# A change to a kernel

A Trainium2 kernel in Tile for eight cores. Each change is traced through the code before it is run; then its result is given, and at the end why.

## The inputs

From the reference program:

~~~python
kernel_name = 'mk_hybrid_d1_jaxref_r8_6f90a3'
~~~

The reference program's inputs, by name, type and shape, before any split over the cores:

~~~text
L0_attn_a_x: bfloat16 [4, 1024, 128]
L0_attn_a_w_attn: bfloat16 [256, 128]
L0_attn_a_b_attn: bfloat16 [256]
L0_attn_a_w_k2: bfloat16 [128, 128]
L0_attn_a_b_k2: bfloat16 [128]
L0_attn_a_w_proj: bfloat16 [128, 128]
L0_attn_a_b_proj: bfloat16 [128]
L0_attn_b_W_in: bfloat16 [128, 512]
L0_attn_b_conv_w: bfloat16 [256, 1, 4]
L0_attn_b_conv_b: bfloat16 [256]
L0_attn_b_W_x: bfloat16 [256, 96]
L0_attn_b_W_dt: bfloat16 [64, 256]
L0_attn_b_b_dt: bfloat16 [256]
L0_attn_b_A_log: bfloat16 [256, 16]
L0_attn_b_D: bfloat16 [256]
L0_attn_b_W_out: bfloat16 [256, 128]
L0_ffn_sw1: bfloat16 [128, 256]
L0_ffn_sw2: bfloat16 [128, 256]
L0_ffn_sw3: bfloat16 [256, 128]
L0_ffn_ew1: bfloat16 [8, 128, 256]
L0_ffn_ew2: bfloat16 [8, 128, 256]
L0_ffn_ew3: bfloat16 [8, 256, 128]
L0_ffn_rw: bfloat16 [128, 8]
L0_ffn_rb: bfloat16 [8]
~~~

## The kernel

This version passes the check below. Parts that the changes do not touch are left out, as marked.

~~~python
import contextlib
import numpy as np
from concourse import mybir, bass
from concourse.libnrt import PhysicalAddress
from concourse.kernels.custom_comms.operand import DstId, remote_transfer
from concourse.kernels.custom_comms.subchip_allgather import plan
A = mybir.ActivationFunctionType
O = mybir.AluOpType
BF, HF, F32, U32 = mybir.dt.bfloat16, mybir.dt.float16, mybir.dt.float32, mybir.dt.uint32
T, D = 1024, 128
LS = [256, 512, 256]
NCH = len(LS)
ST = [sum(LS[:c]) for c in range(NCH)]
# ... lines 14 to 26 left out
def kernel(tc, ins, outs):
    nc = tc.nc
    V, S, G, PE = nc.vector, nc.scalar, nc.gpsimd, nc.tensor
    i_ = lambda n: ins["L0_" + n]
    k = K()
    with contextlib.ExitStack() as st:
# ... lines 33 to 35 left out
        def sb(name, shape, dt=HF, bufs=1):
            return P.tile(shape, dt, tag=name, name=name, bufs=bufs)
# ... lines 38 to 41 left out
        def pv():
            return pt_("pv", 1)
        def ab(dt=F32):
            return pt_("ab", 2, [128, 512] if dt == F32 else [128, 1024], dt)
        def acc():
            return pt_("acc", 1)
# ... lines 48 to 51 left out
        def silu_table():
            if k.table != "silu":
                S.preload_act_table_set("silu_and_others")
                k.table = "silu"
# ... lines 56 to 60 left out
        cc = st.enter_context(tc.collective(
            replica_groups=[list(range(8))],
            shared_outs=[t[:] for t in yfull + xm + yrec + every], sems=4 * NCH))
# ... lines 64 to 83 left out
        blk = (ii[:, None] // 32 == ii[None] // 32) & (ii[:, None] % 32 < 8) & (ii[None] % 32 < 8)
# ... lines 85 to 124 left out
        yar = sb("yar", [128, 8, 8, 32])
        eau = sb("eau", [128, 8, 8, 32])
# ... lines 127 to 177 left out
        blockm = tab[:, 128:256]
# ... lines 179 to 182 left out
        idh = th[:, 0:128]
# ... lines 184 to 194 left out
        def weights():
            V.tensor_copy(selb[:], sel)
            ps = sc()
            for m in range(3):
                PE.matmul(ps[:, m // 2, (m % 2) * 256:(m % 2) * 256 + 256], lhsT=wnat[:, m, :], rhs=selb[:], start=True, stop=True)
            S.copy(wpad[:, 0:2, :].rearrange("p a b -> p (a b)"), ps[:, 0, :])
            S.copy(wpad[:, 2, :], ps[:, 1, 0:256])
        bcol = sb("bcol", [128, 2, 3], F32)
        bt = sb("bt", [128, 2], F32)
        def biases():
            ps = ab()
            for g in range(2):
                PE.matmul(ps[:, 3 * g:3 * g + 3], lhsT=selb[:, g * 128:(g + 1) * 128], rhs=bnat[:], start=(g == 0), stop=(g == 1))
            V.tensor_copy(bcol[:], ps[:, 0:6].rearrange("p (g m) -> p g m", g=2))
            V.tensor_scalar(bcol[:, :, 1], bcol[:, :, 1], row8, None, op0=O.add)
            V.tensor_scalar(bt[:], bcol[:, :, 2], 0.01 * SC, None, op0=O.mult)
# ... lines 211 to 214 left out
        def bound1():
            V.tensor_tensor(sq[:], wnat[:, 0:2, :], wnat[:, 0:2, :], op=O.mult)
            V.tensor_reduce(nr_[:], sq[:], axis=mybir.AxisListType.X, op=O.add)
            G.tensor_tensor(nr_[:], nr_[:], half[:], op=O.pow)
        def bound2():
# ... lines 220 to 224 left out
            V.scalar_tensor_tensor(nr_[:], nr_[:], 11.32, ba_[:], op0=O.mult, op1=O.add)
            V.tensor_tensor(pr_[:], nr_[:, 0:1], nr_[:, 1:2], op=O.mult)
            ps = ab()
# ... lines 228 to 231 left out
        def flag():
            k.flag = nc.values_load(k.fl[0:1, 0:1], engines=(mybir.EngineType.PE, mybir.EngineType.DVE), min_val=0, max_val=1)
        def true_max(cs):
            with tc.If(k.flag > 0):
                nm = sb("nm", [128, 8, 32], HF)
                mrow = sb("mrow", [128, 8], F32)
                V.memset(nm[:], 0.0)
                for t in range(ST[cs[0]] // 128, (ST[cs[-1]] + LS[cs[-1]]) // 128):
                    ts = slice(t * 128, t * 128 + 128)
                    for h in range(8):
                        g, j = h // 4, h % 4
                        rows = slice(32 * j, 32 * j + 8)
                        ps = sc()
                        pf = ps[:].rearrange("p a b -> p (a b)")
                        for o in range(0, (t + 1) * 128, 512):
                            w = min(512, (t + 1) * 128 - o)
                            PE.matmul(pf[:, o:o + w], lhsT=qT[rows, g, ts], rhs=kT[rows, g, o:o + w], start=True, stop=True, tile_position=(32 * j, 0))
                        V.scalar_tensor_tensor(pf[:, ts], strict, -1e30, pf[:, ts], op0=O.mult, op1=O.add)
                        V.tensor_reduce(mrow[:, h:h + 1], pf[:, 0:(t + 1) * 128], axis=mybir.AxisListType.X, op=O.max)
                    V.tensor_scalar(nm[:, :, 8], mrow[:], -1.0, None, op0=O.mult)
                    pt = ab(HF)
                    for g in range(2):
                        PE.transpose(pt[:, g * 128:(g + 1) * 128], nm[:, 4 * g:4 * g + 4, :].rearrange("p j i -> p (j i)"), idh)
                    V.tensor_tensor(qT[:, :, ts], qT[:, :, ts], pt[:, 0:256].rearrange("p (g t) -> p g t", g=2), op=O.add)
        xn = sb("xn", [128, 8, D])
        xnT = sb("xnT", [128, T + 1])
        qT = sb("qT", [128, 2, T])
        kT = sb("kT", [128, 2, T])
        qaT = sb("qaT", [128, 2, T])
        kaT = sb("kaT", [128, 2, T])
        katok = sb("katok", [128, 8, 256])
        vsh = sb("vsh", [128, 8, 64])
        k.S = None
# ... lines 265 to 267 left out
        def xstats(lo, hi):
            a, b = lo // 128, hi // 128
            for t in range(a, b):
                V.bn_stats(xst[:, t, :], xt[:, t, :])
            for t in range(a, b):
                V.bn_aggr(xmv[:, t, :], xst[:, t, :])
            rstd(xmv[:, a:b], xve[:, a:b], b - a)
        def xapply(lo, hi):
            a, n = lo // 128, (hi - lo) // 128
            ps = ab(HF)
            for t in range(a, a + n):
                V.tensor_scalar(xn[:, t, :], xt[:, t, :], xmv[:, t, 0:1], xve[:, t:t + 1], op0=O.subtract, op1=O.mult)
            for t in range(n):
                PE.transpose(ps[:, t * 128:(t + 1) * 128], xn[:, a + t, :], idh)
            V.tensor_copy(xnT[:, lo:hi], ps[:, 0:hi - lo])
        def qk(lo, hi):
            w = hi - lo
            for g in range(2):
                gs = slice(g * 128, g * 128 + 128)
                p1 = ab()
                PE.matmul(p1[:, 0:w], lhsT=wpad[:, 0, gs], rhs=xnT[:, lo:hi], start=True, stop=True)
                V.tensor_scalar(qT[:, g, lo:hi], p1[:, 0:w], bcol[:, g, 0:1], None, op0=O.add)
                p1 = ab()
                PE.matmul(p1[:, 0:w], lhsT=wpad[:, 1, gs], rhs=xnT[:, lo:hi], start=True, stop=True)
                S.activation(kT[:, g, lo:hi], p1[:, 0:w], A.Identity, bias=bcol[:, g, 1:2])
        def vproj(lo, hi):
            ps = ab()
            a, n = lo // 128, (hi - lo) // 128
            for t in range(n):
                PE.matmul(ps[:, t * 64:(t + 1) * 64], lhsT=xnT[:, lo + t * 128:lo + t * 128 + 128], rhs=vsel[:], start=(t == 0), stop=(t == n - 1))
            V.tensor_copy(vaug[:, a:a + n, :, 0:8], ps[:, 0:n * 64].rearrange("p (t h i) -> p t h i", t=n, h=8))
        def qaka(lo, hi):
            w = hi - lo
            for g in range(2):
                gs = slice(g * 128, g * 128 + 128)
                V.scalar_tensor_tensor(qaT[:, g, lo:hi], qT[:, g, lo:hi], 0.02, qT[:, g, lo:hi], op0=O.mult, op1=O.min)
                p2 = ab()
                PE.matmul(p2[:, 0:w], lhsT=wpad[:, 2, gs], rhs=xnT[:, lo:hi], start=True, stop=True)
                S.activation(kaT[:, g, lo:hi], p2[:, 0:w], A.Tanh, bias=bt[:, g:g + 1], scale=0.01 * SC)
                V.tensor_scalar(kaT[:, g, lo:hi], kaT[:, g, lo:hi], 0.5 * SC, 0.5 * SC, op0=O.mult, op1=O.add)
        def vshift(ts):
            ps = ab()
            for t in ts:
                o = t * 128 + 1
                PE.matmul(ps[:, (t - ts[0]) * 64:(t - ts[0] + 1) * 64], lhsT=xnT[:, o:o + 128], rhs=vsel[:], start=(t == ts[0]), stop=(t == ts[-1]))
            n = len(ts)
            V.tensor_copy(vsh[:, ts[0]:ts[0] + n, :], ps[:, 0:n * 64].rearrange("p (t f) -> p t f", t=n))
        def katoks(lo, hi):
            a, n = lo // 128, (hi - lo) // 128
            for g in range(2):
                ps = ab(HF)
                for t in range(n):
                    PE.transpose(ps[:, t * 128:(t + 1) * 128], kaT[:, g, lo + t * 128:lo + t * 128 + 128], idh)
                V.tensor_copy(katok[:, a:a + n, g * 128:(g + 1) * 128], ps[:, 0:n * 128].rearrange("p (t f) -> p t f", t=n))
        class Attn:
            def __init__(self, c):
                self.c, self.kb0, self.L, self.s0 = c, ST[c] // 128, LS[c], ST[c]
                kb0 = self.kb0
                if LS[c] == 512:
# ... lines 327 to 329 left out
                self.work = [(g, pk) for g in range(2) for pk in packs]
                self.i = 0
                self.pend = []
                self.y = [None, None]
                self.done = [False, False]
            def score(self):
                c, L, s0 = self.c, self.L, self.s0
                g, pk = self.work[self.i]
                self.i += 1
                off, segs = 0, []
                for kb, dq in pk:
                    segs.append((kb, dq, off, L - 128 * dq))
                    off += L - 128 * dq
                pts = []
                for jp in range(2):
                    s_ = sc()
                    pt = sb("pt", [128, 2, 512], BF, 4)
# ... lines 347 to 353 stand in the diff
                    for kb, dq, o, w in segs:
                        if kb >= self.kb0:
                            G.affine_select(out=pt[:, :, o:o + 128], in_=pt[:, :, o:o + 128], pattern=[[0, 2], [1, 128]],
                                            compare_op=O.is_ge, fill=0.0, base=0, channel_multiplier=-1)
                    pts.append(pt)
                self.pend.append((g, pts, segs))
            def pvmm(self):
                g, pts, segs = self.pend.pop(0)
                first = self.y[g] is None
                if first:
                    self.y[g] = pv()
                last = self.kb0 + 2 if self.L == 512 else self.kb0 + 1
                for kb, dq, o, w in segs:
                    for j in range(4):
                        PE.matmul(self.y[g][32 * j:32 * j + 32, 128 * dq:self.L], lhsT=vaug[:, kb, 4 * g + j, :], rhs=pts[j // 2][:, j % 2, o:o + w],
                                  start=first, stop=(kb == last), tile_position=(0, 32 * j))
                    first = False
                if segs[-1][0] == last:
                    self.finish(g)
            def step(self, n=1):
                if k.table == "silu":
                    exp_table()
                for _ in range(n):
                    if self.i < len(self.work):
                        self.score()
                        if len(self.pend) > 1:
# ... lines 380 to 385 stand in the diff
                V.tensor_copy(ysb[:, 0:L], self.y[g][:, 0:L])
                ytp = ab()
                for t in range(n):
                    PE.transpose(ytp[:, t * 128:(t + 1) * 128], ysb[:, t * 128:(t + 1) * 128], idf)
                rec = sb("rec", [128, 4, 4], F32, 2)
                yt4 = ytp[:, 0:L].rearrange("p (t j i) -> p t j i", t=n, j=4)
                V.reciprocal(rec[:, 0:n], yt4[:, :, :, 8])
                tsl = slice(kb0, kb0 + n)
# ... lines 394 to 449 stand in the diff
        wpp = sb("wpp", [128, 4, 128], BF)
        bprh = sb("bprh", [1, D], BF)
        fl_ = lambda t: t[:].rearrange("p t d -> p (t d)")
        def proj(c):
            n = LS[c] // 256
            cc.wait_inc(cc.sems[c], 16, acquire=[yfull[c][:]], expected_ns=2500)
            ps = ab()
            for t in range(n):
                o = ps[:, t * 128:(t + 1) * 128]
                PE.matmul(o, lhsT=ones[:, 0:128], rhs=bprh[:], start=(t == 0), stop=False)
                for s in range(2):
# ... lines 461 to 497 stand in the diff
                for t in range(n):
                    o = lg[:, t * 8:t * 8 + 8]
                    PE.matmul(o, lhsT=self.xT[:, t * 128:(t + 1) * 128], rhs=rw[:], start=(t == 0), stop=False)
                    PE.matmul(o, lhsT=ones[:, 0:128], rhs=rb[:], start=False, stop=(t == n - 1))
                lgs, mx, mi, mf, gd, gw, g1, g2 = [sb(nm, [128, 2, w], dt, 2) for nm, w, dt in (
                    ("lgs", 8, F32), ("mx", 8, F32), ("mi", 8, U32), ("mf", 2, F32), ("gd", 1, F32), ("gw", 2, F32), ("g1", 8, F32), ("g2", 8, F32))]
                gt = self.gt = sb("gt", [128, 2, 8], HF, 2)
# ... lines 505 to 522 stand in the diff
                per = 512 // (2 * N)
                es = list(es)
                if self.big:
                    per *= 2
                for i in range(0, len(es), per):
                    blk = es[i:i + per]
                    w = 2 * N * len(blk)
                    s_ = sc() if self.big else ab()
                    sf = s_[:].rearrange("p a b -> p (a b)") if self.big else s_[:]
                    for q, e in enumerate(blk):
# ... lines 533 to 548 stand in the diff
                da = acc()
                pend = []
                per = 512 // N
                def down():
                    e, hh = pend.pop(0)
                    for h in range(2):
                        for t in range(n):
                            PE.matmul(da[:, t * 128:(t + 1) * 128], lhsT=hh[:, h * N + t * 128:h * N + (t + 1) * 128], rhs=w3[:, e, h, :],
                                      start=(e == 8 and h == 0 and t == 0), stop=(e == 7 and h == 1 and t == n - 1))
                def gate(e0):
                    s_ = ab()
                    for e in range(per):
                        for t in range(n):
                            o = e * N + t * 128
                            PE.matmul(s_[:, o:o + 128], lhsT=gt[:, t, e0 + e:e0 + e + 1].to_broadcast([128, 128]), rhs=idh,
                                      start=(o == 0), stop=(o == 384))
                    V.tensor_tensor(xg[:, e0:e0 + per, 0:N], s_[:].rearrange("p (b c) -> p b c", b=per), xT[:, 0:N].unsqueeze(1).to_broadcast([128, per, N]), op=O.mult)
                todo = list(range(0, 8, per))
                for e in EXP:
                    xr = xT[:, 0:N] if e == 8 else xg[:, e, 0:N]
                    s_ = ab()
                    for h in range(2):
                        PE.matmul(s_[:, h * N:(h + 1) * N], lhsT=w2[:, e, h * 128:(h + 1) * 128], rhs=xr, start=True, stop=True)
                    hh = sb("hh", [128, 512], HF, 3)
                    V.tensor_tensor(hh[:, 0:2 * N], self.sl[:, e, 0:2 * N], s_[:, 0:2 * N], op=O.mult)
                    pend.append((e, hh))
                    if e == 8:
                        gate(todo.pop(0))
                        if todo:
                            gate(todo.pop(0))
                    elif todo and e % 2 == 0:
# ... lines 580 to 587 stand in the diff
        tl2 = lambda c: [(x3[c][:, t, :], x4[c][:, t, :]) for t in range(LS[c] // 256)]
        wk = sb("wk", [128, 2, 4, D])
        cbf = sb("cbf", [128, 2], F32)
        na = sb("na", [128, 16], F32)
        dd = sb("dd", [128, 128])
        dcf = sb("dcf", [128, 1], F32)
        k.h = None
        def late_consts():
            V.tensor_copy(idb[:], idh)
            wpz = sb("wpz", [128, 4, 4, 32], BF)
            G.memset(wpz[:], 0.0)
            G.tensor_copy(wpz[:, :, :, 0:8], wpn[:].rearrange("p (s j i) -> p s j i", s=4, j=4))
            ps = ab(BF)
            for s in range(4):
                PE.transpose(ps[:, s * 128:(s + 1) * 128], wpz[:, s].rearrange("p j i -> p (j i)"), idb[:])
            V.tensor_copy(wpp[:].rearrange("p s d -> p (s d)"), ps[:, 0:512])
            bpr2 = sb("bpr2", [1, D], F32)
            G.tensor_scalar(bpr2[:], bpr[:], 2.0, None, op0=O.mult)
            G.tensor_copy(bprh[:], bpr2[:])
        def late_consts2():
            G.memset(xm[0][:, 0:4], 0.0)
            S.activation(na[:], alog[:], A.Exp)
            G.tensor_scalar(na[:], na[:], -1.0, None, op0=O.mult)
            for o in range(2):
                for q in range(4):
                    G.tensor_tensor(wk[:, o, q, :], winx[:, o, :], cwb[:, o, :, q], op=O.mult)
            G.tensor_copy(cbf[:], cb[:])
            G.tensor_copy(dcf[:], dcol[:])
# ... lines 616 to 622 stand in the diff
                self.c, self.L = c, LS[c]
            def head(self):
                c, L = self.c, self.L
                cc.wait_inc(cc.sems[NCH + c], 16, acquire=[xm[c][:]], expected_ns=2500)
                silu_table()
                xc = self.xc = sb("xc", [128, 2, 512], HF, 2)
                for o in range(2):
                    s_ = ab()
# ... lines 631 to 636 stand in the diff
                S.activation(self.zs[:, 0:L], zp[:, 0:L], A.Silu)
                if c + 1 < NCH:
                    V.tensor_copy(xm[c + 1][:, 0:4], xm[c][:, L:L + 4])
# ... lines 640 to 645 stand in the diff
                nc.sync.dma_start(out=scr[:, :], in_=xds[64:96, 0:L])
                self.bcs = []
                for q in range(4):
                    bc = sb("bc", [128, 2, 4, 512], HF, 2)
# ... lines 650 to 657 stand in the diff
                t1 = sb("t1", [128, 512], F32)
                self.delta = delta = sb("delta", [128, 512], F32, 2)
                exp_table()
# ... lines 661 to 705 stand in the diff
                ym = sb("ym", [128, 512], HF, 2)
                V.tensor_tensor(ym[:, 0:L], self.yp[:, 0:L], self.zs[:, 0:L], op=O.mult)
                send(2 * NCH + c, lambda d: ym[:, d * (L // 2):(d + 1) * (L // 2)], lambda s: yrec[c][:, s])
        def mamba_out(c):
            n = LS[c] // 256
            cc.wait_inc(cc.sems[2 * NCH + c], 16, acquire=[yrec[c][:]], expected_ns=2500)
            ps = ab()
            for t in range(n):
                for s in range(2):
                    PE.matmul(ps[:, t * 128:(t + 1) * 128], lhsT=yrec[c][:, s, t * 128:(t + 1) * 128], rhs=wo[:, s, :], start=(t == 0 and s == 0), stop=(t == n - 1 and s == 1))
            V.tensor_tensor(fl_(x3[c]), ps[:, 0:n * 128], fl_(x2[c]), op=O.add)
        def bcast(c):
            cc.remote_dma_broadcast_einops(every[c][:], fl_(x4[c]), remote_sem=cc.sems[3 * NCH + c], repeat="R p f -> S p R f")
        def store(c):
            n = LS[c] // 256
            cc.wait_inc(cc.sems[3 * NCH + c], 16, acquire=[every[c][:]], expected_ns=3000)
            ev = every[c][:].rearrange("p (b r) (t d) -> p b r t d", b=4, t=n)
            ov = outs[0][:, ST[c]:ST[c] + LS[c], :].rearrange("b (r t p) d -> p b r t d", r=2, t=n)
# ... lines 724 to 829 stand in the diff
~~~

## The check

Each version is built for the chip and then run in the instruction-level simulator with its race detector on. The run must end, and the outputs must be finite and agree with the reference within bounds. A version can fail by a data race, a semaphore race, a deadlock, NaN or inf, wrong values, a read of memory that it has not written, or a refusal by the build. The simulator fills memory that was never written with NaN and refuses most reads of bytes that still belong to an earlier tile. Tile gives a tile its slot at its first write; tiles of one tag take their slots in the order in which the code first writes them, while other ready work may be reordered; a deadlock over slots is found when the kernel is built.

## Change 1, to the kernel above

~~~diff
--- before.py
+++ after.py
@@ -347,7 +347,7 @@
                     for kb, dq, o, w in segs:
                         for jj in range(2):
                             j = 2 * jp + jj
-                            rows = slice(32 * j, 32 * j + 9)
+                            rows = slice(32 * j, 32 * j + 32)
                             PE.matmul(s_[:, jj, o:o + w], lhsT=kT[rows, g, kb * 128:kb * 128 + 128],
                                       rhs=qT[rows, g, s0 + 128 * dq:s0 + L], start=True, stop=True, tile_position=(32 * j, 0))
                     S.activation(pt[:, :, 0:off], s_[:, :, 0:off], A.Exp, scale=SC)
@@ -380,6 +380,10 @@
                             self.pvmm()
                     elif self.pend:
                         self.pvmm()
+            def gen(self):
+                while self.i < len(self.work) or self.pend:
+                    self.step(1)
+                    yield
             def finish(self, g):
                 kb0, L, n = self.kb0, self.L, self.L // 128
                 ysb = sb("ysb", [128, 512], F32, 2)
@@ -394,56 +398,61 @@
                 V.tensor_tensor(yar[:, tsl, 4 * g:4 * g + 4, 0:8], yt4[:, :, :, 0:8], rec[:, 0:n].unsqueeze(3).to_broadcast([128, n, 4, 8]), op=O.mult)
                 V.tensor_tensor(eau[:, tsl, 4 * g:4 * g + 4, 0:8], vsh[:, tsl].rearrange("p t (h i) -> p t h i", h=8)[:, :, 4 * g:4 * g + 4],
                                 yar[:, tsl, 4 * g:4 * g + 4, 0:8], op=O.subtract)
-        def ma_scores(t0):
-            ma = sb("w4", [128, 4, 512], HF, 4)[:].rearrange("p j (a q) -> p j a q", q=128)
-            for jp in range(2):
+        def ma_gen(c):
+            LO = LS[c] // 2
+            ysend = sb(f"ysend{c}", [128, 2, 2, LO], HF, 1)
+            mas = {}
+            def scores(tp, jp):
+                if jp == 0:
+                    mas[tp] = sb("w4", [128, 4, 512], HF, 4)[:].rearrange("p j (a q) -> p j a q", q=128)
                 s_ = sc()
                 for tt in range(2):
-                    ts = slice((t0 + tt) * 128, (t0 + tt) * 128 + 128)
+                    t = ST[c] // 128 + 2 * tp + tt
+                    ts = slice(t * 128, t * 128 + 128)
                     for g in range(2):
                         for jj in range(2):
                             rows = slice(32 * (2 * jp + jj), 32 * (2 * jp + jj) + 8)
                             PE.matmul(s_[:, jj, tt * 256 + g * 128:tt * 256 + g * 128 + 128], lhsT=kaT[rows, g, ts], rhs=qaT[rows, g, ts],
                                       start=True, stop=True, tile_position=(rows.start, 0))
-                V.tensor_tensor(ma[:, 2 * jp:2 * jp + 2].rearrange("p j a q -> p (j a) q"), s_[:].rearrange("p j (a q) -> p (j a) q", q=128),
+                V.tensor_tensor(mas[tp][:, 2 * jp:2 * jp + 2].rearrange("p j a q -> p (j a) q"), s_[:].rearrange("p j (a q) -> p (j a) q", q=128),
                                 strict.unsqueeze(1).to_broadcast([128, 8, 128]), op=O.mult)
-            return ma
-        def ma_out(c, tp, ma, ysend):
-            yT = acc()
-            LO = LS[c] // 2
-            for tt in range(2):
-                t = ST[c] // 128 + 2 * tp + tt
-                ts = slice(t * 128, t * 128 + 128)
-                sn = None
-                if t < 7:
-                    sp = ab()
+            for tp in range(LS[c] // 256):
+                scores(tp, 0)
+                yield
+                scores(tp, 1)
+                yield
+                yT = acc()
+                ma = mas[tp]
+                for tt in range(2):
+                    t = ST[c] // 128 + 2 * tp + tt
+                    ts = slice(t * 128, t * 128 + 128)
+                    sn = None
+                    if t < 7:
+                        sp = ab()
+                        for g in range(2):
+                            so = sp[:, g * 128:g * 128 + 128]
+                            PE.matmul(so, lhsT=katok[:, t, g * 128:g * 128 + 128], rhs=eau[:, t, 4 * g:4 * g + 4, :].rearrange("p j i -> p (j i)"), start=(g == 0), stop=(g == 1 and k.S is None))
+                            if k.S is not None:
+                                PE.matmul(so, lhsT=idh, rhs=k.S[:, g, :], start=False, stop=(g == 1))
+                        sn = sb("Sst", [128, 2, 128], HF, 3)
+                        V.tensor_tensor(sn[:], sp[:, 0:256].rearrange("p (g f) -> p g f", g=2), blockm.unsqueeze(1).to_broadcast([128, 2, 128]), op=O.mult)
                     for g in range(2):
-                        so = sp[:, g * 128:g * 128 + 128]
-                        PE.matmul(so, lhsT=katok[:, t, g * 128:g * 128 + 128], rhs=eau[:, t, 4 * g:4 * g + 4, :].rearrange("p j i -> p (j i)"), start=(g == 0), stop=(g == 1 and k.S is None))
-                        if k.S is not None:
-                            PE.matmul(so, lhsT=idh, rhs=k.S[:, g, :], start=False, stop=(g == 1))
-                    sn = sb("Sst", [128, 2, 128], HF, 3)
-                    V.tensor_tensor(sn[:], sp[:, 0:256].rearrange("p (g f) -> p g f", g=2), blockm.unsqueeze(1).to_broadcast([128, 2, 128]), op=O.mult)
-                for g in range(2):
-                    yo = yT[:, g * 256 + tt * 128:g * 256 + tt * 128 + 128]
-                    PE.matmul(yo, lhsT=yar[:, t, 4 * g:4 * g + 4, :].rearrange("p j i -> p (j i)"), rhs=idh, start=(tt == 0 and g == 0), stop=False)
+                        yo = yT[:, g * 256 + tt * 128:g * 256 + tt * 128 + 128]
+                        PE.matmul(yo, lhsT=yar[:, t, 4 * g:4 * g + 4, :].rearrange("p j i -> p (j i)"), rhs=idh, start=(tt == 0 and g == 0), stop=False)
+                        for j in range(4):
+                            PE.matmul(yo[32 * j:32 * j + 32], lhsT=eau[:, t, 4 * g + j, :], rhs=ma[:, j, tt * 2 + g, :], start=False, stop=(tt == 1 and g == 1 and t == 0), tile_position=(0, 32 * j))
                     if k.S is not None:
-                        PE.matmul(yo, lhsT=k.S[:, g, :], rhs=qaT[:, g, ts], start=False, stop=False)
-                    for j in range(4):
-                        PE.matmul(yo[32 * j:32 * j + 32], lhsT=eau[:, t, 4 * g + j, :], rhs=ma[:, j, tt * 2 + g, :], start=False, stop=(tt == 1 and g == 1), tile_position=(0, 32 * j))
-                if sn is not None:
-                    k.S = sn
-            if LO == 128:
-                for h in range(2):
-                    V.tensor_copy(ysend[:, h], yT[:].rearrange("p (g h t) -> p h g t", g=2, h=2)[:, h])
-            else:
-                V.tensor_copy(ysend[:, tp], yT[:].rearrange("p (g t) -> p g t", g=2))
-        def ma_all(c, mid=None):
-            ysend = sb(f"ysend{c}", [128, 2, 2, LS[c] // 2], HF, 1)
-            for tp in range(LS[c] // 256):
-                ma_out(c, tp, ma_scores(ST[c] // 128 + 2 * tp), ysend)
-                if mid:
-                    mid()
+                        for g in range(2):
+                            yo = yT[:, g * 256 + tt * 128:g * 256 + tt * 128 + 128]
+                            PE.matmul(yo, lhsT=k.S[:, g, :], rhs=qaT[:, g, ts], start=False, stop=(tt == 1 and g == 1))
+                    if sn is not None:
+                        k.S = sn
+                    yield
+                if LO == 128:
+                    V.tensor_copy(ysend[:].rearrange("p h g t -> p g h t"), yT[:].rearrange("p (g h t) -> p g h t", g=2, h=2))
+                else:
+                    V.tensor_copy(ysend[:, tp], yT[:].rearrange("p (g t) -> p g t", g=2))
+                yield
             send(c, lambda d: ysend[:, d], lambda s: yfull[c][:, s])
         x1, x2, x3 = [[sb(f"x{i}_{c}", [128, LS[c] // 256, D], F32) for c in range(NCH)] for i in (1, 2, 3)]
         x4 = [sb(f"x4_{c}", [128, LS[c] // 256, D], BF) for c in range(NCH)]
@@ -461,37 +470,37 @@
                     for g in range(2):
                         PE.matmul(o, lhsT=yfull[c][:, s, g, t * 128:(t + 1) * 128], rhs=wpp[:, 2 * s + g, :], start=False, stop=(t == n - 1 and s == 1 and g == 1))
             V.tensor_tensor(fl_(x1[c]), ps[:, 0:n * 128], fl_(xo[c]), op=O.add)
-        def normT(tiles, name):
+        def normT(tiles, xT):
             n = len(tiles)
             xf = sb("xf", [128, 2, D], HF, 2)
-            stt = sb("stt", [128, 8, 6], F32, 3)
-            mv = sb("mv", [128, 8, 2], F32, 3)
-            ve = sb("ve", [128, 8], F32, 3)
+            stt = sb("stt", [128, 2, 6], F32, 3)
+            mv = sb("mv", [128, 2, 2], F32, 3)
+            ve = sb("ve", [128, 2], F32, 3)
             for t, x_ in enumerate(tiles):
                 V.bn_stats(stt[:, t, :], x_)
             for t in range(n):
                 V.bn_aggr(mv[:, t, :], stt[:, t, :])
             rstd(mv, ve, n)
+            yield
             for t, x_ in enumerate(tiles):
                 V.tensor_scalar(xf[:, t, :], x_, mv[:, t, 0:1], ve[:, t:t + 1], op0=O.subtract, op1=O.mult)
             ps = ab(HF)
             for t in range(n):
                 PE.transpose(ps[:, t * 128:(t + 1) * 128], xf[:, t, :], idh)
-            xT = sb(name, [128, 256], HF, 2)
+            yield
             V.tensor_copy(xT[:, 0:n * 128], ps[:, 0:n * 128])
-            return xT
         EXP = [8] + list(range(8))
         class FFN:
             def __init__(self, tiles, big=False):
                 self.tiles, self.n, self.N, self.big = tiles, len(tiles), 128 * len(tiles), big
-                self.xT = normT([t[0] for t in tiles], "xT")
+                self.xT = sb("xT", [128, 256], HF, 2)
+            def gen(self):
+                yield from normT([t[0] for t in self.tiles], self.xT)
                 self.sl = sb("sl", [128, 9, 512], HF, 1)
-            def run(self):
-                self.a([8])
-                self.gates()
-                self.a(range(0, 4))
-                self.a(range(4, 8))
-                self.b()
+                yield from self.a([8])
+                yield from self.gates()
+                yield from self.a(range(2, 8))
+                yield from self.b()
             def gates(self):
                 n = self.n
                 lg = ab()
@@ -505,18 +514,24 @@
                 V.tensor_copy(lgs[:, 0:n], lg[:, 0:n * 8].rearrange("p (t e) -> p t e", t=n))
                 for t in range(n):
                     V.max(mx[:, t, :], lgs[:, t, :])
+                V.tensor_tensor(gd[:, 0:n], mx[:, 0:n, 0:1], mx[:, 0:n, 1:2], op=O.subtract)
+                self.a1(range(0, 2))
+                silu_table()
+                S.activation(gd[:, 0:n], gd[:, 0:n], A.Tanh, scale=0.5)
                 for t in range(n):
                     V.max_index(mi[:, t, :], mx[:, t, :], lgs[:, t, :])
-                V.tensor_tensor(gd[:, 0:n], mx[:, 0:n, 0:1], mx[:, 0:n, 1:2], op=O.subtract)
                 V.tensor_copy(mf[:, 0:n], mi[:, 0:n, 0:2])
-                silu_table()
-                S.activation(gd[:, 0:n], gd[:, 0:n], A.Tanh, scale=0.5)
+                yield
                 V.tensor_scalar(gw[:, 0:n, 0:1], gd[:, 0:n], 0.5, 0.5, op0=O.mult, op1=O.add)
                 V.tensor_scalar(gw[:, 0:n, 1:2], gd[:, 0:n], -0.5, 0.5, op0=O.mult, op1=O.add)
                 for t in range(n):
                     V.tensor_scalar(g1[:, t, :], iota8, mf[:, t, 0:1], gw[:, t, 0:1], op0=O.is_equal, op1=O.mult)
                     V.tensor_scalar(g2[:, t, :], iota8, mf[:, t, 1:2], gw[:, t, 1:2], op0=O.is_equal, op1=O.mult)
                 V.tensor_tensor(gt[:, 0:n], g1[:, 0:n], g2[:, 0:n], op=O.add)
+                yield
+            def a1(self, es):
+                for _ in self.a(es):
+                    pass
             def a(self, es):
                 silu_table()
                 N = self.N
@@ -533,16 +548,12 @@
                         for h in range(2):
                             o = (2 * q + h) * N
                             PE.matmul(sf[:, o:o + N], lhsT=w1[:, e, h * 128:(h + 1) * 128], rhs=self.xT[:, 0:N], start=True, stop=True)
-                    if blk[0] == 8:
-                        so = self.sl[:, 8, 0:w]
-                    elif N == 256:
+                    if N == 256 or blk[0] == 8:
                         so = self.sl[:].rearrange("p a b -> p (a b)")[:, blk[0] * 512:blk[0] * 512 + w]
+                        S.activation(so, sf[:, 0:w], A.Silu)
                     else:
-                        so = self.sl[:, blk[0]:blk[0] + len(blk), 0:256]
-                        sf = sf[:, 0:w].rearrange("p (a b) -> p a b", a=len(blk))
-                        S.activation(so, sf, A.Silu)
-                        continue
-                    S.activation(so, sf[:, 0:w], A.Silu)
+                        S.activation(self.sl[:, blk[0]:blk[0] + len(blk), 0:256], sf[:, 0:w].rearrange("p (a b) -> p a b", a=len(blk)), A.Silu)
+                    yield
             def b(self):
                 N, n, xT, gt = self.N, self.n, self.xT, self.gt
                 xg = sb("xg", [128, 8, 256], HF, 1)
@@ -580,8 +591,10 @@
                         gate(todo.pop(0))
                     if len(pend) > 1:
                         down()
+                    yield
                 while pend:
                     down()
+                yield
                 for t, (xi, xo_) in enumerate(self.tiles):
                     V.tensor_tensor(xo_, da[:, t * 128:(t + 1) * 128], xi, op=O.add)
         tl1 = lambda c: [(x1[c][:, t, :], x2[c][:, t, :]) for t in range(LS[c] // 256)]
@@ -616,7 +629,8 @@
             G.tensor_scalar(dd[:], idf, dcf[:, 0:1], None, op0=O.mult)
         def mamba_in(c):
             LO = LS[c] // 2
-            xT = normT([x2[c][:, t, :] for t in range(LO // 128)], "xT2")
+            xT = sb("xT2", [128, 256], HF, 2)
+            yield from normT([x2[c][:, t, :] for t in range(LO // 128)], xT)
             send(NCH + c, lambda d: xT[:, 0:LO], lambda s: xm[c][:, 4 + s * LO:4 + (s + 1) * LO])
         class Mamba:
             def __init__(self, c):
@@ -631,6 +645,7 @@
                     for q in range(4):
                         PE.matmul(s_[:, 0:L], lhsT=wk[:, o, q, :], rhs=xm[c][:, 1 + q:1 + q + L], start=(q == 0), stop=(q == 3))
                     S.activation(xc[:, o, 0:L], s_[:, 0:L], A.Silu, bias=cbf[:, o:o + 1])
+                    yield
                 zp = ab()
                 PE.matmul(zp[:, 0:L], lhsT=winz[:], rhs=xm[c][:, 4:4 + L], start=True, stop=True)
                 self.zs = sb("zs", [128, 512], HF, 2)
@@ -640,6 +655,7 @@
                 xd = ab()
                 for o in range(2):
                     PE.matmul(xd[0:96, 0:L], lhsT=wx[:, o, :], rhs=xc[:, o, 0:L], start=(o == 0), stop=(o == 1))
+                yield
                 xds = self.xds = sb("xds", [96, 512], HF, 2)
                 V.tensor_copy(xds[:, 0:L], xd[0:96, 0:L])
                 scr = DR.tile([32, L], HF, tag=f"scr{c}", name=f"scr{c}")
@@ -650,8 +666,6 @@
                     for w in range(2):
                         nc.sync.dma_start(out=bc[:, w, :, 0:L], in_=scr[16 * w + 4 * q:16 * w + 4 * q + 4, :].unsqueeze(0).to_broadcast([128, 4, L]))
                     self.bcs.append(bc)
-            def softplus(self):
-                xc, xds, L = self.xc, self.xds, self.L
                 dl = ab()
                 PE.matmul(dl[:, 0:L], lhsT=bdt[:], rhs=ones[:, 0:L], start=True, stop=False)
                 PE.matmul(dl[:, 0:L], lhsT=wdt[:], rhs=xds[0:64, 0:L], start=False, stop=True)
@@ -661,45 +675,60 @@
                 S.activation(t1[:, 0:L], dl[:, 0:L], A.Abs)
                 S.activation(t1[:, 0:L], t1[:, 0:L], A.Exp, scale=-1.0)
                 S.activation(t1[:, 0:L], t1[:, 0:L], A.Ln, bias=1.0)
+                yield
                 V.scalar_tensor_tensor(delta[:, 0:L], dl[:, 0:L], 0.0, t1[:, 0:L], op0=O.max, op1=O.add)
                 self.u = sb("u", [128, 512], HF, 2)
                 V.tensor_tensor(self.u[:, 0:L], delta[:, 0:L], xc[:, 0, 0:L], op=O.mult)
                 self.hn = sb("hn", [128, 16], HF, 2)
-                self.yp, self.hcs, self.dAs = None, [], []
-            def decay(self, qs=range(4)):
+                self.yp, self.hcs, self.dAs, self.bbs = None, [], [], []
+            def decay(self, q):
                 exp_table()
                 L = self.L
                 per = 512 // L
-                for q in qs:
-                    if q % per == 0:
-                        w4 = sb("w4", [128, 4, 512], HF, 4)[:].rearrange("p a b -> p (a b)")[:, 0:4 * per * L].rearrange("p (a b) -> p a b", b=L)
-                    dA = w4[:, q % per * 4:q % per * 4 + 4]
-                    for n in range(4):
-                        S.activation(dA[:, n, 0:L], self.delta[:, 0:L], A.Exp, scale=na[:, 4 * q + n:4 * q + n + 1])
-                    self.dAs.append(dA)
-            def quad(self, q):
+                if q % per == 0:
+                    self.w4 = sb("w4", [128, 4, 512], HF, 4)[:].rearrange("p a b -> p (a b)")[:, 0:4 * per * L].rearrange("p (a b) -> p a b", b=L)
+                dA = self.w4[:, q % per * 4:q % per * 4 + 4]
+                for n in range(4):
+                    S.activation(dA[:, n], self.delta[:, 0:L], A.Exp, scale=na[:, 4 * q + n:4 * q + n + 1])
+                self.dAs.append(dA)
+            def drive(self, q):
                 L, bc = self.L, self.bcs[q]
-                dA, bb = self.dAs[q], sb("bb", [128, 4, 512], HF, 2)
-                hc = hs = sb("hs", [128, 4, 512], HF, 4)
+                bb = sb("bb", [128, 4, 512], HF, 2)
                 w = 512 // L
                 for n in range(0, 4, w):
                     G.tensor_tensor(bb[:, n:n + w, 0:L], bc[:, 0, n:n + w, 0:L], self.u[:, 0:L].unsqueeze(1).to_broadcast([128, w, L]), op=O.mult)
-                for n in range(4):
-                    V.tensor_tensor_scan(hs[:, n, 0:L], dA[:, n, 0:L], bb[:, n, 0:L], 0.0 if k.h is None else k.h[:, 4 * q + n:4 * q + n + 1], O.mult, O.add)
-                V.tensor_copy(self.hn[:, 4 * q:4 * q + 4], hs[:, :, L - 1])
-                for n in range(0, 2, w):
-                    G.tensor_tensor(hc[:, n:n + w, 0:L], hs[:, n:n + w, 0:L], bc[:, 1, n:n + w, 0:L], op=O.mult)
-                V.tensor_tensor(hc[:, 2:4, 0:L], hs[:, 2:4, 0:L], bc[:, 1, 2:4, 0:L], op=O.mult)
-                self.hcs.append(hc)
+                self.bbs.append(bb)
+            def scans(self):
+                L = self.L
+                w = 512 // L
+                self.drive(0)
+                for q in range(4):
+                    if q < 3:
+                        self.drive(q + 1)
+                    hs, bc = sb("hs", [128, 4, 512], HF, 4), self.bcs[q]
+                    for n in range(4):
+                        V.tensor_tensor_scan(hs[:, n, 0:L], self.dAs[q][:, n], self.bbs[q][:, n, 0:L], 0.0 if k.h is None else k.h[:, 4 * q + n:4 * q + n + 1], O.mult, O.add)
+                        yield
+                    V.tensor_copy(self.hn[:, 4 * q:4 * q + 4], hs[:, :, L - 1])
+                    last = q == 3
+                    if not last:
+                        for n in range(0, 2, w):
+                            G.tensor_tensor(hs[:, n:n + w, 0:L], hs[:, n:n + w, 0:L], bc[:, 1, n:n + w, 0:L], op=O.mult)
+                    n0 = 0 if last else 2
+                    V.tensor_tensor(hs[:, n0:4, 0:L], hs[:, n0:4, 0:L], bc[:, 1, n0:4, 0:L], op=O.mult)
+                    self.hcs.append(hs)
+                    if self.c > 0 and q > 0:
+                        self.ysum(q - 1)
+                    yield
             def ysum(self, q):
                 L = self.L
                 if self.yp is None:
-                    self.yp = acc()
+                    self.yp = pv() if self.c > 0 else acc()
                     PE.matmul(self.yp[:, 0:L], lhsT=dd[:], rhs=self.xc[:, 0, 0:L], start=True, stop=False)
                 for n in range(4):
                     PE.matmul(self.yp[:, 0:L], lhsT=idh, rhs=self.hcs[q][:, n, 0:L], start=False, stop=(q == 3 and n == 3))
             def tail(self):
-                for q in range(4):
+                for q in range(4) if self.c == 0 else [3]:
                     self.ysum(q)
                 k.h = self.hn
                 c, L = self.c, self.L
@@ -724,106 +753,128 @@
             for r_ in range(2):
                 for t in range(n):
                     (nc.sync if r_ else nc.scalar).dma_start(out=ov[:, :, r_, t], in_=ev[:, :, r_, t])
+        def along(main, *side, n=None):
+            while n is None or n > 0:
+                if next(main, k) is k:
+                    return
+                for g, m in side:
+                    take(g, m)
+                n = None if n is None else n - 1
+        def take(g, n):
+            for _ in range(n):
+                next(g, k)
         R = [(0, 256), (256, 768), (768, 1024)]
         ET = mybir.EngineType
-        with tc.manual_schedule(engines={ET.Activation}):
-            with tc.manual_schedule(engines={ET.DVE, ET.PE, ET.Pool}):
-                G.memset(xnT[:, T:T + 1], 0.0)
-                xstats(*R[0])
-                weights()
-                xapply(*R[0])
-                bound1()
-                biases()
-                bound2()
-                qk(*R[0])
-                flag()
-                xstats(256, 1024)
-                AT = [Attn(c) for c in range(NCH)]
-                M = [Mamba(c) for c in range(NCH)]
-                true_max([0])
-                AT[0].score()
-                xapply(*R[1])
-                vproj(*R[0])
-                AT[0].score()
-                vshift([0, 1])
-                qaka(*R[0])
-                xapply(*R[2])
-                AT[0].pvmm()
-                katoks(*R[0])
-                AT[0].pvmm()
-                qk(*R[1])
-                qk(*R[2])
-                true_max([1, 2])
-            AT[1].step(1)
+        with tc.manual_schedule(engines={ET.Activation, ET.DVE, ET.PE, ET.Pool}):
+            G.memset(xnT[:, T:T + 1], 0.0)
+            xstats(*R[0])
+            weights()
+            xapply(*R[0])
+            bound1()
+            biases()
+            bound2()
+            qk(*R[0])
+            flag()
+            xstats(256, 1024)
+            AT = [Attn(c) for c in range(NCH)]
+            M = [Mamba(c) for c in range(NCH)]
+            true_max([0])
+            AT[0].score()
+            xapply(*R[1])
+            vproj(*R[0])
+            AT[0].score()
+            qaka(*R[0])
+            vshift([0, 1])
+            AT[0].pvmm()
+            qk(*R[1])
+            katoks(*R[0])
+            AT[0].pvmm()
+            xapply(*R[2])
+            qk(*R[2])
+            true_max([1, 2])
+            a1, a2 = AT[1].gen(), AT[2].gen()
+            take(a1, 1)
+            late_consts()
             vproj(*R[1])
-            late_consts()
-            ma_all(0, lambda: AT[1].step(2))
-            with tc.high_priority(offset=300):
-                proj(0)
-                f = FFN(tl1(0))
+            m0 = ma_gen(0)
+            take(m0, 1)
+            take(a1, 1)
+            along(m0, (a1, 1), n=3)
+            along(m0)
             vproj(*R[2])
+            vshift([2, 3, 4, 5, 6, 7])
+            take(a1, 1)
             late_consts2()
-            AT[1].step(2)
             qaka(*R[1])
+            take(a1, 1)
+            proj(0)
+            f = FFN(tl1(0)).gen()
+            take(f, 2)
             qaka(*R[2])
-            with tc.high_priority(offset=300):
-                f.run()
-            vshift([2, 3, 4, 5, 6, 7])
+            take(f, 6)
+            along(f, (a1, 1), n=5)
             katoks(*R[1])
+            along(f, (a1, 1))
+            along(a1)
+            i0 = mamba_in(0)
+            take(i0, 1)
             katoks(*R[2])
-            AT[1].step(2)
-            with tc.high_priority(offset=300):
-                mamba_in(0)
-            AT[1].step(20)
-            with tc.high_priority(offset=300):
-                M[0].head()
-                M[0].softplus()
-            M[0].decay()
-            M[0].quad(0)
-            M[0].quad(1)
-            ma_all(1)
-            AT[2].step(2)
-            M[0].quad(2)
-            M[0].quad(3)
-            with tc.high_priority(offset=300):
-                proj(1)
-                f = FFN(tl1(1))
-                f.run()
+            along(i0)
+            m1 = ma_gen(1)
+            take(a2, 1)
+            take(m1, 2)
+            take(a2, 1)
+            take(m1, 2)
+            h = M[0].head()
+            along(h, (m1, 1))
+            for q in range(4):
+                M[0].decay(q)
+            s0 = M[0].scans()
+            along(m1, (s0, 1))
+            along(a2, (s0, 2), n=2)
+            proj(1)
+            f = FFN(tl1(1)).gen()
+            along(f, (s0, 1), n=11)
+            along(s0)
+            along(f, (a2, 1))
+            along(mamba_in(1), (a2, 1))
             M[0].tail()
-            with tc.high_priority(offset=300):
-                mamba_in(1)
-            AT[2].step(20)
-            ma_all(2)
-            with tc.high_priority(offset=300):
-                M[1].head()
-                M[1].softplus()
-            M[1].decay()
+            along(a2)
+            h = M[1].head()
+            m2 = ma_gen(2)
+            take(m2, 2)
+            along(h, (m2, 1))
+            along(m2)
+            M[1].decay(0)
+            M[1].decay(1)
+            s1 = M[1].scans()
+            take(s1, 2)
+            proj(2)
+            mamba_out(0)
+            f = FFN(tl1(2) + tl2(0), big=True).gen()
+            along(f, (s1, 1), n=8)
+            M[1].decay(2)
+            M[1].decay(3)
+            along(f, (s1, 1))
+            along(mamba_in(2), (s1, 1))
+            bcast(0)
+            along(s1)
+            M[1].tail()
+            along(M[2].head())
             for q in range(4):
-                M[1].quad(q)
-            with tc.high_priority(offset=300):
-                proj(2)
-                mamba_out(0)
-                f = FFN(tl1(2) + tl2(0), big=True)
-                f.run()
-                mamba_in(2)
-            M[1].tail()
-            bcast(0)
-            with tc.high_priority(offset=300):
-                M[2].head()
-                M[2].softplus()
-            M[2].decay()
+                M[2].decay(q)
             store(0)
-            for q in range(4):
-                M[2].quad(q)
-            with tc.high_priority(offset=300):
-                mamba_out(1)
-                f = FFN(tl2(1), big=True)
-                f.run()
+            s2 = M[2].scans()
+            take(s2, 4)
+            mamba_out(1)
+            f = FFN(tl2(1), big=True).gen()
+            along(f, (s2, 2), n=8)
+            along(s2)
             M[2].tail()
+            along(f)
             bcast(1)
             store(1)
             mamba_out(2)
-            f = FFN(tl2(2), big=True)
-            f.run()
+            along(FFN(tl2(2), big=True).gen())
             bcast(2)
             store(2)
~~~

### Trace

1. Hunks in order.
- `score`: K rows 9 to 32, reading `kT`/`qT` rows 9..31 of each group.
- `Attn.gen`: one `step` per yield.
- `ma_gen` replaces `ma_scores`/`ma_out`/`ma_all`: tags `w4`, `sc`, `ab`, `acc`, `Sst`, `ysend{c}`; the `k.S` product moves last.
- `normT` becomes a generator; `stt`, `mv`, `ve` shrink to 2 tiles; `ps` of tag `ab` lives across a yield.
- FFN: experts 0 and 1 move inside `gates`; `a`, `gates`, `b` yield.
- `head` absorbs `softplus`; `xd` and `dl` (tag `ab`) live across yields.
- `decay(q)`, `drive`, `scans`; `yp` is `pv()` for c > 0.
- The schedule puts all four engines in manual order and interleaves generators.

2. Do rows 9..31 hold written zeros? `qk` writes all 128 partitions of both tensors, since the output is `p1[:, 0:w]`, from `wpad[:, 0, gs]` for `qT` and from `wpad[:, 1, gs]` for `kT`. `weights` builds those columns by a product with `selb`, `biases` builds `bcol` likewise, and `row8` is added to the K bias. The definitions of `sel` and `row8` are left out; the names and the 8-of-32 layout in `blk` fit zeros beyond row 8. `true_max` adds an `nm` cleared by `V.memset(nm[:], 0.0)`. K=32 at `tile_position=(32 * j, 0)` fills one row strip. Bytes are written; the values follow the padding.

3. `ma_gen` accumulation. For tt=0, g=0 `start` is true. The Trainium skill's PSUM page says that this clears the bits of the whole bank on the written quadrants, so g=1 and tt=1 overwrite fresh columns with the 128-row `yar` product. The four `eau` products then add. At t=0 `k.S` is None and is skipped; at t=1 `k.S` is the state from t=0, and its product carries `stop=(tt == 1 and g == 1)`. The `t == 0` stop never fires, but every tt=1 has `k.S` set. State update `k.S = sn` still follows use. At t=7 `sn` stays None. Sums are the same terms as before.

4. `ysend` for LO=128: the output is viewed p g h t, the input "p (g h t)" with t=128; element (g,h,t) goes to `ysend[h,g,t]`, the old result.

5. Producers before `m0`: `qaka(R0)`, `vshift([0, 1])`, both AT[0] `pvmm` calls (each finishing one g, if its pack ends at kb 1), and `katoks(R0)` all precede it. For `a1`, packs are in left-out lines; six blocks with `last` = kb0+2 suggest five packs per g, 10 scores and 11 steps. Steps 1, 2, then 3 to 5 come before `vshift([2..7])`. Step 5 does product 4; step 6 does product 5 and `finish(0)`, which reads `vsh` 2..5, after that `vshift`. `vproj(R1)` precedes step 2. `m1` starts after `along(a1)` and `katoks(R2)`; `m2` after `along(a2)`. All reads have writers.

6. Can `ab` (two slots) lock up? `take(f, 2)` leaves `ps` of `normT` live, and `qaka(R2)` then needs two `p2` tiles in turn. The first takes the other slot and is released once Tanh has read it; the second takes that freed slot, as allocation is from a free pool. A strict rotation would instead wait for `V.tensor_copy(xT...)`, which sits later on DVE, but slots are handed out from the free pool. Elsewhere: `dl` live plus one `sp` of an `ma_gen` step makes two; `s0`/`s1` take no `ab`; in `gates`, `lg` is copied before `a1`. Never three live.

7. `acc` (one slot): `m0` ends before FFN 0 reaches `b`; `m1` ends before `proj(1)`; M[0] takes `acc` only in `tail`, after f(1); `m2` ends before the big FFN. While `yT` of `m1` is live across `head`, `head` uses only `ab`. `pv` (one slot): M[1] takes it in `scans` at q=1, after `along(a2)`; it is held to `tail`, before M[2]'s scans. No attention is left by then.

8. `scans` and `decay` counts for M[1]. Each q gives 4+1 yields. `take(s1, 2)` plus `n=8` is 10, exactly q=0 and q=1. `dAs[2]` is first indexed on trip 11, after `M[1].decay(2)`. Does f give 8 yields? `normT` 2, expert 8 one, `gates` 2, experts 2..7 at per=2 three: 8.

9. Table sets across yields: `a` calls `silu_table()` once. For f(0), `take(f, 2)` then `take(f, 6)` covers 1+2+3 yields, so attention Exp interleaves only in `b`. f(1) has 2+1+2+6=11, matched by `n=11` with `s0`, which issues no activation. The decays after 8 also fall at the `b` boundary.

10. Slots of `w4` (4): with `mas[1]` live, M[0] adds two. M[1] uses up to four after `m2` ends. `hs` (4): M[0] keeps four until `tail`, before `s1`. `bb` (2): `drive(q+1)` reuses q-1's slot, whose scans are earlier on DVE. `bc` (2): `bc[2]` waits for q=0's products, and `drive(2)` comes after them in Pool order; `bc[3]` likewise. Does a waiting `bc[3]` DMA on SP block the `ma_gen(1)` send that `proj(1)` needs? SP is not in the manual set, so ready work can pass it; the body of `send` is left out.

11. `scans` results: `hn` is copied before the in-place product; `k.h` is set by the previous `tail` before `s1` and `s2` start. `ysum` 0..2 run in scans and 3 in `tail` for c > 0; all four in `tail` for c = 0. Each adds once, with start on `dd` and stop at q=3, n=3.

12. FFN blocks: range(0,2) in `gates`, range(2,8) after. N=128 big gives per=4: blocks 2..5 and 6..7, 1024 and 512 columns in `sf`, into `sl[:, 2:6, 0:256]`. N=256 big gives 1024 contiguous columns. All nine experts are written before `b`. `normT` has at most 2 tiles (`tl1(2) + tl2(0)`), within the shrunk statistics. Gate weights keep their inputs: `mi` still follows `mx` and `lgs`.

13. Cross-core order: each send (`m0`, `mamba_in`, `tail`, `bcast`) precedes its wait in the same program on every core; `proj(2)` follows `along(m2)`, `mamba_out(0)` follows `M[0].tail()`, `bcast(0)` follows the big FFN. No wait precedes its own send.

14. Weighing: no certain fault was met. The riskiest new access is `p2` of `qaka(R2)` while `normT`'s `ps` is live, closed by the Tanh read `S.activation(kaT[:, g, lo:hi], p2[:, 0:w], A.Tanh, ...)` freeing the other `ab` slot. Remaining doubt is a slot deadlock under full manual order; second, the unseen padding of rows 9..31. The forecast is a pass.

Verdict before the run: it passes the check (chance of passing: 80 in 100).

### Result

The version passed the check.

## Why change 1 passed

A near version read memory that it had not written, or went out of bounds:

~~~text
concourse.bass_interp.WorkerFailure: Worker process crashed during simulation: 1 (exit code 1), 2 (exit code 1), 3 (exit code 1), 4 (exit code 1), 5 (exit code 1), 6 (exit code 1), 7 (exit code 1), 8 (exit code 1)
Worker 1 raised RuntimeError: Attempt to read data for sbuf tensor vsh_214 (id: 65) accessed memory that's uninitialized
(The other workers' errors are in this exception's `raised`, and on stderr.)
~~~

From that version to this one:

~~~diff
--- before.py
+++ after.py
@@ -785,6 +785,6 @@
             AT[0].score()
             qaka(*R[0])
+            vshift([0, 1])
             AT[0].pvmm()
-            vshift([0, 1])
             qk(*R[1])
             katoks(*R[0])
~~~

The pass turns on a read inside the first `AT[0].pvmm()`. When a pack ends at block `last`, `pvmm` calls `self.finish(g)`, and `finish` reads `vsh[:, tsl]` to form `eau`; for chunk 0, `tsl` is tiles 0 and 1. The packs are in left-out lines, but `AT[0]` gets two `score` and two `pvmm` calls for the two values of `g`, so each `g` has one pack and the first `pvmm` finishes g = 0. The only writer of those tiles is `vshift([0, 1])`, through `V.tensor_copy(vsh[:, ts[0]:ts[0] + n, :], ...)`. PE and DVE are under `tc.manual_schedule`, so their work keeps the order in which it is written, and a dependency can only reach back to a write already traced.

The change places `vshift([0, 1])` after `qaka(*R[0])` and before the first `AT[0].pvmm()`. The near version differs only in having that call after this `pvmm`. Then `finish(0)` reads `vsh` before any write, and the message says so: `sbuf tensor vsh_214` "accessed memory that's uninitialized". It names the tensor, not the reading line; the reader is the `eau` subtract, since the first `pvmm` is the only call that `vshift([0, 1])` was moved across, and that subtract is the only read of `vsh` in `pvmm` and `finish`. The earlier kernel was protected the same way: `vshift([0, 1])` stood before both calls. Later chunks are covered by `vshift([2, 3, 4, 5, 6, 7])`, which precedes the sixth step of `a1`. The deciding rule, write before read in the order written, comes from the code and the check's text.

The trace in hindsight. The forecast was right. The deciding order was only half closed: step 5 put `vshift([0, 1])` and both `pvmm` calls before `m0`, but did not compare the two with each other. It did so only for `a1`, where `finish(0)` comes in the generator's sixth step. The riskiest access named in step 14 was `p2`, not `vsh`. Step 5's five packs, step 2's padding and step 10's `send` rest on left-out lines. The pass settles the doubts over `ab` slots, rows 9..31 and the waiting `bc` DMA for this build and simulator only; a chip was not run.

To carry over. When calls are reordered in a manual schedule, open each call and list what it reads on its last trip, as `pvmm` does through `finish`. Then check that the writer of exactly those tiles is called earlier, separately for each chunk.
